# A change to a kernel

A Trainium2 kernel in Tile for eight cores. Each change is traced through the code before it is run; then its result is given, and at the end why.

## The inputs

From the reference program:

~~~python
kernel_name = 'mk_seq_postln_d2_jaxref_r8_3bbc88'
~~~

The reference program's inputs, by name, type and shape, before any split over the cores:

~~~text
L0_attn_x: bfloat16 [4, 1024, 256]
L0_attn_slope_rate: bfloat16 [16, 1, 1]
L0_attn_W_qkvu: bfloat16 [1024, 256]
L0_attn_W_out: bfloat16 [256, 256]
L0_ffn_w_gate_up: bfloat16 [2048, 256]
L0_ffn_w_proj: bfloat16 [256, 1024]
L1_attn_Wq: bfloat16 [256, 256]
L1_attn_bq: bfloat16 [256]
L1_attn_Wk: bfloat16 [256, 256]
L1_attn_bk: bfloat16 [256]
L1_attn_Wv: bfloat16 [256, 256]
L1_attn_bv: bfloat16 [256]
L1_attn_Wo: bfloat16 [256, 256]
L1_attn_bo: bfloat16 [256]
L1_ffn_W_fc: bfloat16 [1024, 256]
L1_ffn_W_proj: bfloat16 [256, 1024]
~~~

## The kernel

This version passes the check below.

~~~python
from contextlib import ExitStack
import numpy as np
import ml_dtypes
import concourse.bass as bass
import concourse.tile as tile
from concourse import mybir
from concourse.libnrt import (
    PhysicalAddress,
    get_dma_mask_from_physical,
    logical_to_physical_core_id,
)
from concourse.kernels.custom_comms.operand import DstId, remote_transfer
BF = mybir.dt.bfloat16
F32 = mybir.dt.float32
ACT = mybir.ActivationFunctionType
OP = mybir.AluOpType
AX = mybir.AxisListType
GROUPS = [list(range(8))]
CORES = ("core_a", "core_b", "hbm")
def input_shard_spec():
    return {
        "L0_attn_x": (("core_a", "core_b"), None, None),
        "L0_ffn_w_gate_up": (CORES, None),
        "L0_ffn_w_proj": (None, CORES),
        "L1_attn_Wq": (CORES, None),
        "L1_attn_Wk": (CORES, None),
        "L1_attn_Wv": (CORES, None),
        "L1_attn_Wo": (CORES, None),
        "L1_ffn_W_fc": (CORES, None),
        "L1_ffn_W_proj": (None, CORES),
    }
def _consts():
    p = np.arange(128)
    blk = ((p[:, None] // 16) == (p[None, :] // 16)).astype(np.float32)
    half = 8
    inv = (1.0 / (np.float32(10000.0) ** (np.arange(half, dtype=np.float32) / half))).astype(np.float32)
    t = np.arange(1024, dtype=np.float32)
    ang = (t[None, :] * inv[p % 8][:, None]).astype(np.float32)
    cos = np.cos(ang)
    sin = np.sin(ang) * np.where((p % 16) < 8, -1.0, 1.0)[:, None]
    cs = np.stack([cos, sin], axis=1).reshape(128, 2, 2, 512).transpose(2, 0, 1, 3)
    s = p[:, None].astype(np.float32)
    tt = p[None, :].astype(np.float32)
    dist = np.maximum(tt - s, 0.0)
    caus = (tt >= s).astype(np.float32)
    tp1 = np.broadcast_to(tt + 1.0, (128, 128))
    vd = np.stack([127.0 - p] + [511.0 - 128 * c - p for c in range(4)], axis=1)
    f = np.concatenate([dist, tp1, vd, np.full((128, 1), -0.5), blk], axis=1).astype(np.float32)
    h2 = np.stack([np.zeros((128, 1)), np.ones((128, 1))]).astype(np.float32)
    bf = ml_dtypes.bfloat16
    return f, caus.astype(bf), h2, np.ascontiguousarray(cs).astype(bf)
def kernel(tc, ins, outs):
    nc = tc.nc
    out = outs[0]
    cf, cb, chalf, ccs = _consts()
    d_cf = nc.inline_tensor(cf, name="kc_f32")
    d_cb = nc.inline_tensor(cb, name="kc_bf16")
    d_half = nc.inline_tensor(chalf, name="kc_half")
    d_cs = nc.inline_tensor(ccs, name="kc_cs")
    es = ExitStack()
    with es:
        cp = es.enter_context(tc.sbuf_pool(name="cp", bufs=1))
        wk = es.enter_context(tc.sbuf_pool(name="wk", bufs=2))
        ps = es.enter_context(tc.psum_pool(name="ps", bufs=2))
        MB = 3
        pid = nc.sync.partition_id()
        half = pid % 2
        xin = ins["L0_attn_x"]
        slope = ins["L0_attn_slope_rate"]
        wv_ = ins["L0_attn_W_qkvu"].rearrange("(t p) d -> p t d", p=128)
        warm = cp.tile([128, 2], F32, name="warm")
        nc.vector.memset(warm[:], 0.0)
        ones_m = cp.tile([128, 128], BF, name="ones_m")
        nc.vector.memset(ones_m[:], 1.0)
        nc.scalar.activation(warm[:, 1:2], warm[:, 0:1], ACT.Silu)
        wqk = cp.tile([128, 8, 256], BF, name="wqk")
        nc.scalar.dma_start(out=wqk[:, 0:4, :], in_=wv_[:, 0:4, :])
        slb = cp.tile([128, 16], BF, name="slb")
        nc.sync.dma_start(out=slb[:], in_=slope.rearrange("h a b -> (a b) h").to_broadcast([128, 16]))
        x0 = cp.tile([128, 4, 256], BF, name="x0")
        nc.sync.dma_start(
            out=x0[:], in_=xin[0, bass.ds(half * 512, 512), :].rearrange("(c p) d -> p c d", p=128)
        )
        kf = cp.tile([128, cf.shape[1]], F32, name="kf")
        nc.sync.dma_start(out=kf[:], in_=d_cf[:, :])
        nc.scalar.dma_start(out=wqk[:, 4:8, :], in_=wv_[:, 4:8, :])
        wcat = cp.tile([128, 20, 64], BF, name="wcat")
        wcf = wcat[:].rearrange("p a b -> p (a b)")
        nc.scalar.dma_start(out=wcf[:, 0:512].rearrange("p (t d) -> p t d", t=2), in_=ins["L0_ffn_w_gate_up"].rearrange("(t p) d -> p t d", p=128))
        nc.scalar.dma_start(out=wcf[:, 512:768].rearrange("p (t d) -> p t d", t=2), in_=ins["L0_ffn_w_proj"].rearrange("(t p) d -> p t d", p=128))
        slp = cp.tile([128, 2], BF, name="slp")
        for T in range(2):
            nc.sync.dma_start(out=slp[:, T : T + 1], in_=slope[T * 8 : T * 8 + 8, 0, :].unsqueeze(1).to_broadcast([8, 16, 1]))
        xp = cp.tile([128, 4, 256], BF, name="xp")
        nc.sync.dma_start(out=xp[:], in_=xin[0, 0:512, :].rearrange("(c p) d -> p c d", p=128))
        hm = cp.tile([128, 1], F32, name="hm")
        nc.sync.dma_start(out=hm[:], in_=d_half[bass.ds(half, 1), :, :].rearrange("a p f -> p (a f)"))
        wout = cp.tile([128, 2, 256], BF, name="wout")
        nc.sync.dma_start(out=wout[:], in_=ins["L0_attn_W_out"].rearrange("(t p) d -> p t d", p=128))
        wat = cp.tile([128, 256], BF, name="wat")
        for i, nm in enumerate(["Wq", "Wk", "Wv", "Wo"]):
            nc.sync.dma_start(out=wat[32 * i : 32 * i + 32, :], in_=ins["L1_attn_" + nm][:, :])
        nc.sync.dma_start(out=wcf[:, 768:1024], in_=ins["L1_ffn_W_fc"][:, :])
        nc.sync.dma_start(out=wcf[:, 1024:1280].rearrange("p (t d) -> p t d", t=2), in_=ins["L1_ffn_W_proj"].rearrange("(t p) d -> p t d", p=128))
        cs = cp.tile([128, 2, 512], BF, name="cs")
        nc.sync.dma_start(out=cs[:], in_=d_cs[bass.ds(half, 1), :, :, :].rearrange("a p k t -> p (a k) t"))
        ident_t = cp.tile([128, 128], BF, name="ident")
        ident = ident_t[:]
        nc.gpsimd.memset(ident, 1.0)
        nc.gpsimd.affine_select(out=ident, in_=ident, compare_op=OP.is_equal, fill=0.0, base=0, pattern=[[-1, 128]], channel_multiplier=1)
        qM = cp.tile([128, 2, 4, 8, 128], BF, name="qM")
        nc.vector.memset(qM[:, 0].bitcast(F32), 0.0)
        nc.gpsimd.memset(qM[:, 1].bitcast(F32), 0.0)
        qM1 = cp.tile([128, 2, 4, 8, 128], BF, name="qM1")
        nc.gpsimd.memset(qM1[:, 0].bitcast(F32), 0.0)
        nc.vector.memset(qM1[:, 1].bitcast(F32), 0.0)
        brow = cp.tile([128, 6, 256], BF, name="brow")
        nc.gpsimd.memset(brow[:].bitcast(F32), 0.0)
        for i, nm in ((0, "bq"), (2, "bk"), (4, "bv"), (5, "bo")):
            nc.sync.dma_start(out=brow[0:1, i, :], in_=ins["L1_attn_" + nm][:].unsqueeze(0))
        dist = kf[:, 0:128]
        tp1 = kf[:, 128:256]
        vdc = kf[:, 256:261]
        neghalf = kf[:, 261:262]
        blk = kf[:, 262:390]
        def transpose_to(dst, srcs, eng):
            pt = ps.tile([128, 8, 128], BF, name="pt", tag="m", bufs=MB)
            n = len(srcs)
            for i, src in enumerate(srcs):
                nc.tensor.transpose(pt[:, i, :], src, ident)
            if eng == "act":
                nc.scalar.copy(dst, pt[:, 0:n, :])
            else:
                nc.vector.tensor_copy(dst, pt[:, 0:n, :])
        def chunks(t, c):
            return [t[:, c, e * 128 : e * 128 + 128] for e in range(2)]
        FLG = cp.tile([128, 8, 1], F32, name="FLG")
        G1 = cp.tile([128, 8, 768], BF, name="G1")
        G2 = cp.tile([128, 8, 640], BF, name="G2")
        GQ = cp.tile([128, 8, 256], BF, name="GQ")
        kvm = [cp.tile([128, 528], BF, name="kvm%d" % c) for c in range(4)]
        kvr = [cp.tile([128, 528], BF, name="kvr%d" % c) for c in range(4)]
        gas = [cp.tile([128, 8, 256], BF, name="ga%d" % i) for i in range(4)]
        cc = es.enter_context(
            tc.collective(
                replica_groups=GROUPS, shared_outs=[FLG[:], G1[:], G2[:], GQ[:]] + [g[:] for g in kvr] + [g[:] for g in gas], sems=16
            )
        )
        for c in range(4):
            nc.gpsimd.memset(kvm[c][:, 256:528].rearrange("p (h d) -> p h d", d=17)[:, :, 16:17], 1.0)
        man = tc.manual_schedule(engines={mybir.EngineType.PE, mybir.EngineType.Activation, mybir.EngineType.DVE, mybir.EngineType.Pool})
        man.__enter__()
        pw = ps.tile([128, 1, 128], F32, name="pw", tag="m", bufs=MB)
        def keep_busy(n):
            for _ in range(n):
                nc.tensor.matmul(pw[:, 0, 0:128], lhsT=ones_m[:], rhs=ones_m[:], start=True, stop=True)
        keep_busy(30)
        wqT = cp.tile([128, 2, 8, 128], BF, name="wqT")
        xT = cp.tile([128, 2, 4, 128], BF, name="xT")
        xpT = cp.tile([128, 2, 4, 128], BF, name="xpT")
        nsl = cp.tile([128, 16], F32, name="nsl")
        varg = cp.tile([128, 5, 16], F32, name="varg")
        vdec = cp.tile([128, 5, 16], F32, name="vdec")
        gam = cp.tile([128, 2], F32, name="gam")
        nsp = cp.tile([128, 2], F32, name="nsp")
        qdec = cp.tile([128, 2, 128], BF, name="qdec")
        dtab = cp.tile([128, 16, 128], BF, name="dtab")
        nc.vector.tensor_scalar(nsl[:], slb[:], -1.0, None, op0=OP.mult)
        transpose_to(
            wqT[:, :, 0:4, :],
            [wqk[:, t, e * 128 : e * 128 + 128] for e in range(2) for t in range(4)],
            "dve",
        )
        keep_busy(8)
        transpose_to(
            xT[:].rearrange("p e c t -> p (e c) t"),
            [x0[:, c, e * 128 : e * 128 + 128] for e in range(2) for c in range(4)],
            "dve",
        )
        transpose_to(
            wqT[:, :, 4:8, :],
            [wqk[:, t, e * 128 : e * 128 + 128] for e in range(2) for t in range(4, 8)],
            "dve",
        )
        nc.vector.tensor_tensor(
            varg[:], vdc.unsqueeze(2).to_broadcast([128, 5, 16]), nsl[:].unsqueeze(1).to_broadcast([128, 5, 16]), OP.mult
        )
        dargs = []
        for T in range(2):
            darg = wk.tile([128, 8, 128], F32, name="darg", tag="th8")
            nc.gpsimd.tensor_tensor(
                darg[:], dist.unsqueeze(1).to_broadcast([128, 8, 128]), nsl[:, T * 8 : T * 8 + 8].unsqueeze(2).to_broadcast([128, 8, 128]), OP.mult
            )
            nc.gpsimd.affine_select(
                out=darg[:], in_=darg[:], compare_op=OP.is_ge, fill=-1e5, base=0, pattern=[[0, 8], [1, 128]], channel_multiplier=-1
            )
            dargs.append(darg)
        sgn1 = wk.tile([128, 12, 64], BF, name="sgn", tag="ab")
        nc.scalar.activation(sgn1[:], wcat[:, 0:12, :], ACT.Sign)
        xTf = [xT[:, e, :, :].rearrange("p c t -> p (c t)") for e in range(2)]
        qT = cp.tile([128, 2, 512], BF, name="qT")
        kT = cp.tile([128, 2, 512], BF, name="kT")
        for dst, base in ((qT, 0), (kT, 2)):
            pq = ps.tile([128, 2, 512], F32, name="pq", tag="S")
            for T in range(2):
                for e in range(2):
                    nc.tensor.matmul(pq[:, T, :], lhsT=wqT[:, e, base + T, :], rhs=xTf[e], start=(e == 0), stop=(e == 1))
            nc.scalar.activation(dst[:], pq[:], ACT.Silu)
        for h in range(8):
            nc.sync.dma_start(
                out=qM[16 * h : 16 * h + 16, :, :, h, :], in_=qT[16 * h : 16 * h + 16, :, :].rearrange("p T (c t) -> p T c t", c=4)
            )
        transpose_to(
            xpT[:].rearrange("p e c t -> p (e c) t"),
            [xp[:, c, e * 128 : e * 128 + 128] for e in range(2) for c in range(4)],
            "dve",
        )
        nc.vector.tensor_scalar(nsp[:], slp[:], -1.0, None, op0=OP.mult)
        wq = cp.tile([128, 20, 64], BF, name="wq")
        def ternary(lo, hi):
            n = hi - lo
            sgn = sgn1 if lo == 0 else wk.tile([128, n, 64], BF, name="sgn", tag="ab")
            if lo:
                nc.scalar.activation(sgn[:], wcat[:, lo:hi, :], ACT.Sign)
            with nc.allow_low_precision(reason="reference rounds the group scale to bf16"):
                ssum = wk.tile([128, n], F32, name="ssum")
                nc.vector.tensor_reduce(ssum[:], wcat[:, lo:hi, :], axis=AX.X, op=OP.add, apply_absolute_value=True)
                scl = wk.tile([128, n], BF, name="scl")
                nc.vector.tensor_scalar(scl[:], ssum[:], 1.0 / 64.0, 1e-8, op0=OP.mult, op1=OP.max)
                thr = wk.tile([128, n], F32, name="thr")
                nc.vector.tensor_scalar(thr[:], scl[:], 0.5, None, op0=OP.mult)
            def fin():
                gt = wk.tile([128, n, 64], BF, name="gt", tag="h2")
                nc.vector.tensor_tensor(gt[:], wcat[:, lo:hi, :], sgn[:], OP.mult)
                nc.gpsimd.tensor_tensor(sgn[:], sgn[:], scl[:].unsqueeze(2).to_broadcast([128, n, 64]), OP.mult)
                nc.vector.tensor_tensor(gt[:], gt[:], thr[:].unsqueeze(2).to_broadcast([128, n, 64]), OP.is_gt)
                nc.vector.tensor_tensor(wq[:, lo:hi, :], gt[:], sgn[:], OP.mult)
            return fin
        fin1 = ternary(0, 12)
        wqf = wq[:].rearrange("p a b -> p (a b)")
        vus, kts = [], []
        for c in range(4):
            kvu = ps.tile([128, 2, 512], F32, name="kvu", tag="S")
            for e in range(2):
                nc.tensor.matmul(
                    kvu[:, 0, :], lhsT=xT[:, e, c, :], rhs=wqT[:, e, 2:6, :].rearrange("p t o -> p (t o)"), start=(e == 0), stop=(e == 1)
                )
            for e in range(2):
                nc.tensor.matmul(
                    kvu[:, 1, 0:256], lhsT=xT[:, e, c, :], rhs=wqT[:, e, 6:8, :].rearrange("p t o -> p (t o)"), start=(e == 0), stop=(e == 1)
                )
            vu = cp.tile([128, 512], BF, name="vu%d" % c)
            vus.append(vu)
            if c < 3:
                kt = cp.tile([128, 256], BF, name="kt%d" % c)
                nc.scalar.activation(kt[:], kvu[:, 0, 0:256], ACT.Silu)
                kts.append(kt)
            nc.vector.tensor_copy(vu[:], kvu[:].rearrange("p a b -> p (a b)")[:, 256:768])
        pay1 = cp.tile([128, 768], BF, name="pay1")
        pay2 = cp.tile([128, 640], BF, name="pay2")
        payq = cp.tile([128, 4, 2, 32], BF, name="payq")
        kvs = []
        for c in range(4):
            kv = ps.tile([128, 2, 512], F32, name="kvp", tag="S") if c < 2 else ps.tile([128, 1, 512], F32, name="kvp", tag="m", bufs=MB)
            for e in range(2):
                nc.tensor.matmul(
                    kv[:, 0, :], lhsT=xpT[:, e, c, :], rhs=wqT[:, e, 2:6, :].rearrange("p t o -> p (t o)"), start=(e == 0), stop=(e == 1)
                )
            kt = wk.tile([128, 256], BF, name="ktp", bufs=4)
            nc.scalar.activation(kt[:], kv[:, 0, 0:256], ACT.Silu)
            kvs.append((kv, kt))
        fin1()
        fin2 = ternary(12, 20)
        nc.scalar.activation(vdec[:], varg[:], ACT.Exp)
        nc.scalar.activation(gam[:], nsp[:], ACT.Exp, scale=128.0)
        for T in range(2):
            nc.scalar.activation(qdec[:, T, :], tp1, ACT.Exp, scale=nsp[:, T : T + 1])
        for T in range(2):
            nc.scalar.activation(dtab[:, T * 8 : T * 8 + 8, :], dargs[T][:], ACT.Exp)
        for c in range(4):
            kv, kt = kvs[c]
            vt = wk.tile([128, 16, 16], BF, name="vtp", tag="vt", bufs=4)
            nc.vector.tensor_tensor(
                vt[:], kv[:, 0, 256:512].rearrange("p (h d) -> p h d", d=16), vdec[:, 1 + c, :].unsqueeze(2).to_broadcast([128, 16, 16]), OP.mult
            )
            kvs[c] = (kt, vt[:].rearrange("p h d -> p (h d)"))
        transpose_to(
            pay1[:].rearrange("p (a o) -> p a o", o=128),
            [wqf[:, t * 256 + e * 128 : t * 256 + e * 128 + 128] for e in range(2) for t in range(2)]
            + [wqf[:, 512 + t * 128 : 512 + t * 128 + 128] for t in range(2)],
            "dve",
        )
        cc.remote_dma_broadcast_einops(G1[:], pay1[:], remote_sem=cc.sems[0], repeat="R p f -> S p R f")
        su = ps.tile([128, 2, 2, 128], F32, name="su", tag="acc", bufs=1)
        su2 = ps.tile([128, 2, 2, 128], F32, name="su2", tag="m", bufs=MB)
        st_ps = su[:, 0]
        for c in range(4):
            kt, vtf = kvs[c]
            for T in range(2):
                nc.tensor.matmul(
                    st_ps[:, T, :], lhsT=kt[:, T * 128 : T * 128 + 128], rhs=vtf[:, T * 128 : T * 128 + 128],
                    start=(c == 0 and T == 0), stop=(c == 3), skip_group_check=True,
                )
        ups = []
        for c in range(3):
            vt = wk.tile([128, 16, 16], BF, name="vt", bufs=4)
            nc.gpsimd.tensor_tensor(
                vt[:], vus[c][:, 0:256].rearrange("p (h d) -> p h d", d=16), vdec[:, 0, :].unsqueeze(2).to_broadcast([128, 16, 16]), OP.mult
            )
            vtf = vt[:].rearrange("p h d -> p (h d)")
            up = (su[:, 1], su2[:, 0], su2[:, 1])[c]
            for T in range(2):
                nc.tensor.matmul(
                    up[:, T, :], lhsT=kts[c][:, T * 128 : T * 128 + 128], rhs=vtf[:, T * 128 : T * 128 + 128],
                    start=(c == 1 and T == 0), stop=True, skip_group_check=True,
                )
            ups.append(up)
        qd = cp.tile([128, 2, 4, 128], BF, name="qd")
        nc.vector.tensor_tensor(
            qd[:], qT[:].rearrange("p T (c t) -> p T c t", t=128), qdec[:].unsqueeze(2).to_broadcast([128, 2, 4, 128]), OP.mult
        )
        Sf = cp.tile([128, 4, 2, 128], F32, name="Sf")
        Sb = cp.tile([128, 4, 2, 128], BF, name="Sb")
        blk2 = blk.unsqueeze(1).to_broadcast([128, 2, 128])
        nc.vector.tensor_scalar(Sf[:, 0], st_ps, hm[:], None, op0=OP.mult)
        nc.gpsimd.tensor_tensor(Sb[:, 0], Sf[:, 0], blk2, OP.mult)
        for c in range(3):
            for T in range(2):
                nc.vector.scalar_tensor_tensor(
                    Sf[:, c + 1, T, :], Sf[:, c, T, :], gam[:, T : T + 1], ups[c][:, T, :], op0=OP.mult, op1=OP.add
                )
            nc.gpsimd.tensor_tensor(Sb[:, c + 1], Sf[:, c + 1], blk2, OP.mult)
        fin2()
        woT = cp.tile([128, 2, 256], BF, name="woT")
        transpose_to(
            woT[:].rearrange("p e (t o) -> p (e t) o", t=2),
            [wout[:, t, e * 128 : e * 128 + 128] for e in range(2) for t in range(2)],
            "act",
        )
        pt2 = ps.tile([128, 8, 128], BF, name="pt2", tag="m", bufs=MB)
        for e in range(2):
            nc.tensor.transpose(pt2[:, e, :], wat[:, e * 128 : e * 128 + 128], ident)
            nc.tensor.transpose(pt2[:, 2 + e, :], wqf[:, 768 + e * 128 : 768 + e * 128 + 128], ident)
            nc.tensor.transpose(pt2[:, 4 + e, :], wqf[:, 1024 + e * 128 : 1024 + e * 128 + 128], ident)
        for qk in range(2):
            for w in range(2):
                nc.vector.tensor_copy(
                    payq[:, 2 * qk + w].rearrange("p e (h two d) -> p e h two d", two=2, d=8),
                    pt2[:, 0:2, 32 * qk : 32 * qk + 32].rearrange("p e (h two d) -> p e h two d", two=2, d=8)
                    if w == 0
                    else pt2[:, 0:2, 32 * qk : 32 * qk + 32].rearrange("p e (h two d) -> p e h two d", two=2, d=8)[:, :, :, ::-1, :],
                )
        nc.scalar.copy(pay2[:, 0:128].rearrange("p (a o) -> p a o", o=64), pt2[:, 0:2, 64:128])
        nc.scalar.copy(pay2[:, 128:640].rearrange("p (a o) -> p a o", o=128), pt2[:, 2:6, :])
        cc.remote_dma_broadcast_einops(
            GQ[:].rearrange("p a (r f) -> p a r f", f=32), payq[:].rearrange("p i e f -> p (i e) f"),
            remote_sem=cc.sems[10], repeat="R p a f -> S p a R f",
        )
        cc.remote_dma_broadcast_einops(G2[:], pay2[:], remote_sem=cc.sems[1], repeat="R p f -> S p R f")
        for i in (0, 2):
            s4 = brow[0:1, i, :].rearrange("p (h two d) -> p h two d", two=2, d=8)
            d4 = brow[0:1, i + 1, :].rearrange("p (h two d) -> p h two d", two=2, d=8)
            for w in range(2):
                nc.gpsimd.tensor_copy(d4[:, :, w, :], s4[:, :, 1 - w, :])
        man.__exit__(None, None, None)
        def ln_g(y, dst, tag):
            st = wk.tile([128, 6], F32, name="st" + tag)
            nc.vector.bn_stats(st[:], y)
            mv = wk.tile([128, 2], F32, name="mv" + tag)
            nc.vector.bn_aggr(mv[:], st[:])
            yield
            rs = wk.tile([128, 1], F32, name="rs" + tag)
            nc.gpsimd.tensor_scalar(rs[:], mv[:, 1:2], 1e-5, None, op0=OP.add)
            nc.gpsimd.tensor_tensor(rs[:], rs[:], neghalf, OP.pow)
            yield
            nc.vector.tensor_scalar(dst, y, mv[:, 0:1], rs[:], op0=OP.subtract, op1=OP.mult)
        def ln(y, dst, tag):
            for _ in ln_g(y, dst, tag):
                pass
        x1 = cp.tile([128, 4, 256], BF, name="x1")
        x1T = cp.tile([128, 4, 2, 128], BF, name="x1T")
        x2 = cp.tile([128, 4, 256], BF, name="x2")
        x2T = cp.tile([128, 4, 2, 128], BF, name="x2T")
        def l0_attn(c):
            vu = vus[c]
            o_ps = ps.tile([128, 256], F32, name="o_ps", tag="m", bufs=MB)
            for T in range(2):
                at = ps.tile([128, 8, 128], F32, name="at", tag="S")
                for b in range(2):
                    nc.tensor.matmul(
                        at[:, b * 4 : b * 4 + 4, :], lhsT=kT[:, T, c * 128 : c * 128 + 128], rhs=qM[:, T, c, b * 4 : b * 4 + 4, :],
                        start=True, stop=True,
                    )
                yield
                ar = wk.tile([128, 8, 128], BF, name="ar", tag="ar")
                nc.scalar.copy(ar[:], at[:])
                yield
                ab = wk.tile([128, 8, 128], BF, name="ab")
                nc.vector.tensor_tensor(ab[:], ar[:], dtab[:, T * 8 : T * 8 + 8, :], OP.mult)
                yield
                for h in range(8):
                    hh = T * 8 + h
                    nc.tensor.matmul(
                        o_ps[:, hh * 16 : hh * 16 + 16], lhsT=ab[:, h, :], rhs=vu[:, hh * 16 : hh * 16 + 16],
                        start=(hh == 0), stop=False, skip_group_check=True,
                    )
                yield
            for T in range(2):
                nc.tensor.matmul(
                    o_ps[:, T * 128 : T * 128 + 128], lhsT=qd[:, T, c, :], rhs=Sb[:, c, T, :], start=False, stop=(T == 1), skip_group_check=True
                )
            sq = wk.tile([128, 256], F32, name="sq")
            ms = wk.tile([128, 1], F32, name="ms")
            nc.scalar.activation(sq[:], o_ps[:], ACT.Square, accum_out=ms[:])
            rr = wk.tile([128, 1], F32, name="rr")
            nc.gpsimd.tensor_scalar(rr[:], ms[:], 1.0 / 256.0, 1e-6, op0=OP.mult, op1=OP.add)
            nc.gpsimd.tensor_tensor(rr[:], rr[:], neghalf, OP.pow)
            gg = wk.tile([128, 256], BF, name="gg")
            nc.vector.tensor_tensor(gg[:], o_ps[:], vu[:, 256:512], OP.mult)
            yield
            gT = wk.tile([128, 2, 128], BF, name="gT")
            transpose_to(gT[:], [gg[:, T * 128 : T * 128 + 128] for T in range(2)], "act")
            yield
            yp = ps.tile([128, 256], F32, name="yp", tag="m", bufs=MB)
            for T in range(2):
                nc.tensor.matmul(yp[:], lhsT=gT[:, T, :], rhs=woT[:, T, :], start=(T == 0), stop=(T == 1))
            yield
            y = wk.tile([128, 256], F32, name="y", tag="y")
            nc.vector.scalar_tensor_tensor(y[:], yp[:], rr[:], x0[:, c, :], op0=OP.mult, op1=OP.add)
            yield from ln_g(y[:], x1[:, c, :], "a")
            yield
            transpose_to(x1T[:, c], chunks(x1, c), "act")
        def proj_res(h, w, resid, dst, tag):
            h2 = wk.tile([128, 8, 128], BF, name="h2", tag="h2")
            for q in range(2):
                hq = h[:, q * 4 : q * 4 + 4, :]
                if tag == "b":
                    nc.scalar.activation(h2[:, q * 4 : q * 4 + 4, :], hq, ACT.Square)
                elif tag == "e" and q == 1:
                    nc.scalar.activation(h2[:, 4:8, :], hq, ACT.Square)
                elif q == 0 and tag != "e":
                    nc.gpsimd.tensor_tensor(h2[:, 0:4, :], hq, hq, OP.mult)
                else:
                    nc.vector.tensor_tensor(h2[:, q * 4 : q * 4 + 4, :], hq, hq, OP.mult)
            yp = ps.tile([128, 257], F32, name="ypp", tag="m", bufs=MB)
            for i in range(8):
                nc.tensor.matmul(yp[:, 0:256], lhsT=h[:, i, :], rhs=w(i), start=(i == 0), stop=False, skip_group_check=True)
            yield
            for i in range(8):
                nc.tensor.matmul(yp[:, 256:257], lhsT=h2[:, i, :], rhs=ones_m[:, 0:1], start=False, stop=(i == 7), skip_group_check=True)
            rr = wk.tile([128, 1], F32, name="rr" + tag)
            nc.vector.tensor_scalar(rr[:], yp[:, 256:257], 1.0 / 1024.0, 1.1920929e-07, op0=OP.mult, op1=OP.add)
            nc.gpsimd.tensor_tensor(rr[:], rr[:], neghalf, OP.pow)
            yield
            y = wk.tile([128, 256], F32, name="yq", tag="y")
            nc.vector.scalar_tensor_tensor(y[:], yp[:, 0:256], rr[:], resid, op0=OP.mult, op1=OP.add)
            yield from ln_g(y[:], dst, tag)
        sgs = {}
        def ffn0(c):
            if c == 0:
                cc.wait_inc(cc.sems[0], 16, acquire=[G1[:]])
            hb = wk.tile([128, 8, 128], BF, name="hb", tag="hb")
            for q in range(2):
                gp = ps.tile([128, 2, 4, 128], F32, name="gp", tag="S")
                for w in range(2):
                    for i in range(4):
                        for e in range(2):
                            lo = e * 256 + (i % 2) * 128
                            nc.tensor.matmul(
                                gp[:, w, i, :], lhsT=G1[:, w * 4 + q * 2 + i // 2, lo : lo + 128],
                                rhs=x1T[:, c, e, :], start=(e == 0), stop=(e == 1),
                            )
                yield
                sg = wk.tile([128, 4, 128], BF, name="sg", bufs=3)
                sgs[c] = nc.scalar.activation(sg[:], gp[:, 0], ACT.Silu)
                yield
                nc.vector.tensor_tensor(hb[:, q * 4 : q * 4 + 4, :], sg[:], gp[:, 1], OP.mult)
                yield
            yield from proj_res(hb, lambda i: G1[:, i, 512:768], x1[:, c, :], x2[:, c, :], "b")
            yield
            transpose_to(x2T[:, c], chunks(x2, c), "act")
        def qkv(c):
            if c == 0:
                cc.wait_inc(cc.sems[10], 16, acquire=[GQ[:]])
                cc.wait_inc(cc.sems[1], 16, acquire=[G2[:]])
            vp = ps.tile([128, 256], F32, name="vp", tag="m", bufs=MB)
            for e in range(2):
                nc.tensor.matmul(
                    vp[:].rearrange("p (r f) -> p r f", f=32), lhsT=x2T[:, c, e, :], rhs=G2[:, :, e * 64 : e * 64 + 32],
                    start=(e == 0), stop=False,
                )
            nc.tensor.matmul(vp[:], lhsT=ones_m[:], rhs=brow[:, 4, :], start=False, stop=True)
            yield
            va = kvm[c][:, 256:528].rearrange("p (h d) -> p h d", d=17)
            nc.scalar.copy(va[:, :, 0:16], vp[:].rearrange("p (h d) -> p h d", d=16))
            yield
            for base in (2, 0):
                pq = ps.tile([128, 2, 2, 128], F32, name="pq1", tag="m", bufs=MB)
                for w in range(2):
                    for T in range(2):
                        for e in range(2):
                            nc.tensor.matmul(
                                pq[:, w, T, :], lhsT=GQ[:, (base + w) * 2 + e, T * 128 : T * 128 + 128], rhs=x2T[:, c, e, :],
                                start=(e == 0), stop=False,
                            )
                        nc.tensor.matmul(pq[:, w, T, :], lhsT=brow[:, base + w, T * 128 : T * 128 + 128], rhs=ones_m[:], start=False, stop=True)
                yield
                tb = wk.tile([128, 2, 2, 128], BF, name="tb", tag="tb")
                nc.vector.tensor_tensor(
                    tb[:], pq[:], cs[:, :, c * 128 : c * 128 + 128].unsqueeze(2).to_broadcast([128, 2, 2, 128]), OP.mult
                )
                yield
                if base == 2:
                    nc.gpsimd.tensor_tensor(kvm[c][:, 0:256].rearrange("p (T t) -> p T t", T=2), tb[:, 0], tb[:, 1], OP.add)
                else:
                    q1 = wk.tile([128, 2, 128], BF, name="q1")
                    nc.gpsimd.tensor_tensor(q1[:], tb[:, 0], tb[:, 1], OP.add)
                    for h in range(8):
                        nc.sync.dma_start(out=qM1[16 * h : 16 * h + 16, :, c, h, :], in_=q1[16 * h : 16 * h + 16, :, :])
        def send_kv(c):
            for arm in tc.SwitchCoreId([mybir.EngineType.Pool], n=256):
                lg, n4 = arm.logical, arm.node_id_4 & 1
                r = lg % 8
                dst = logical_to_physical_core_id(lg - r + (r ^ 1), n4, trn_type="TRN2")
                pa = PhysicalAddress.from_phys(dst)
                mask = get_dma_mask_from_physical(arm.pa.phys, dst)
                cc.remote_dma_fused(
                    [
                        remote_transfer(
                            dst_ids=[DstId(rid=pa.rid, pnc=pa.pnc)], dma_engine_mask=mask, remote_sem=cc.sems[2 + c].sem,
                            src=kvm[c][:], dst=kvr[c][:],
                        )
                    ]
                )
                cc.wait_inc(cc.sems[2 + c], bin(mask).count("1"), acquire=[kvr[c][:]])
        dsum = cp.tile([128, 4, 16], F32, name="dsum")
        def send_flags():
            ds = dsum[:].rearrange("p i h -> p (i h)")
            mm = wk.tile([128, 2], F32, name="mm")
            nc.vector.tensor_reduce(mm[:, 0:1], ds, axis=AX.X, op=OP.max)
            nc.vector.tensor_reduce(mm[:, 1:2], ds, axis=AX.X, op=OP.min)
            ok = wk.tile([128, 2], F32, name="ok")
            nc.vector.tensor_scalar(ok[:, 0:1], mm[:, 0:1], 1e25, None, op0=OP.is_lt)
            nc.vector.tensor_scalar(ok[:, 1:2], mm[:, 1:2], 1e-25, None, op0=OP.is_gt)
            okb = wk.tile([128, 1], BF, name="okb")
            nc.vector.tensor_tensor(okb[:], ok[:, 0:1], ok[:, 1:2], OP.mult)
            pf = ps.tile([128, 1], F32, name="pf", tag="acc", bufs=1)
            nc.tensor.matmul(pf[:], lhsT=ones_m[:], rhs=okb[:], start=True, stop=True)
            fl = wk.tile([128, 1], F32, name="fl")
            nc.vector.tensor_copy(fl[:], pf[:])
            cc.remote_dma_broadcast_einops(FLG[:], fl[:], remote_sem=cc.sems[11], repeat="R p f -> S p R f")
            cc.wait_inc(cc.sems[11], 16, acquire=[FLG[:]])
            nc.vector.tensor_reduce(bad_f[:], FLG[:].rearrange("p r f -> p (r f)"), axis=AX.X, op=OP.add)
            nc.vector.tensor_scalar(bad_i[:], bad_f[:], 1023.5, None, op0=OP.is_lt)
        bad_f = cp.tile([128, 1], F32, name="bad_f")
        bad_i = cp.tile([128, 1], mybir.dt.int32, name="bad_i")
        def guarded(i):
            o_ps = ps.tile([128, 16, 17], F32, name="o_g", tag="acc", bufs=1)
            for T in range(2):
                for h in range(8):
                    hh = T * 8 + h
                    sp = ps.tile([128, 8, 128], F32, name="sp", tag="S")
                    for r in range(2):
                        for j in range(4):
                            nc.tensor.matmul(
                                sp[:, r * 4 + j, :], lhsT=qM1[:, T, i, h, :], rhs=(kvr if r else kvm)[j][:, T * 128 : T * 128 + 128],
                                start=True, stop=True,
                            )
                    nm = wk.tile([128, 1], F32, name="nm")
                    nc.vector.tensor_reduce(nm[:], sp[:], axis=AX.XY, op=OP.max)
                    nc.vector.tensor_scalar(nm[:], nm[:], -0.25, None, op0=OP.mult)
                    pb = wk.tile([128, 8, 128], BF, name="pb", bufs=3)
                    nc.scalar.activation(pb[:], sp[:], ACT.Exp, bias=nm[:], scale=0.25)
                    pT = wk.tile([128, 8, 128], BF, name="pT", tag="ar")
                    transpose_to(pT[:], [pb[:, m, :] for m in range(8)], "dve")
                    for r in range(2):
                        for j in range(4):
                            nc.tensor.matmul(
                                o_ps[:, hh, :], lhsT=pT[:, r * 4 + j, :], rhs=(kvr if r else kvm)[j][:, 256 + hh * 17 : 273 + hh * 17],
                                start=(hh == 0 and r == 0 and j == 0), stop=(hh == 15 and r == 1 and j == 3), skip_group_check=True,
                            )
            return o_ps
        def send_again(i, xo):
            ga = GQ[:] if i == 3 else G1[:, :, i * 256 : i * 256 + 256]
            cc.remote_dma_broadcast_einops(ga, xo[:], remote_sem=cc.sems[12 + i], repeat="R p f -> S p R f")
            cc.wait_inc(cc.sems[12 + i], 16, acquire=[ga])
            store(i, ga)
        units = [(i, r, j, T) for i in range(4) for j in range(4) for r in range(2) for T in range(2)]
        no_sync = mybir.DependencyInfo(mybir.DependencyClass.NoSync, mybir.DependencyReason.DATA)
        acc = {}
        def kv_of(u):
            return (kvr if u[1] else kvm)[u[2]]
        def scores(u):
            i, r, j, T = u
            sp = ps.tile([128, 8, 128], F32, name="sp", tag="S")
            for b in range(2):
                nc.tensor.matmul(
                    sp[:, b * 4 : b * 4 + 4, :], lhsT=kv_of(u)[:, T * 128 : T * 128 + 128], rhs=qM1[:, T, i, b * 4 : b * 4 + 4, :],
                    start=True, stop=True,
                )
            pb = wk.tile([128, 8, 128], BF, name="pb", bufs=3)
            e = nc.scalar.activation(pb[:], sp[:], ACT.Exp, scale=0.25)
            tc.add_manual_dep(e.ins, sgs[3].ins.name, no_sync, reason="exps follow the last silu: one table load")
            return pb
        def values(u, pb):
            i, r, j, T = u
            if (r, j, T) == (0, 0, 0):
                acc[i] = ps.tile([128, 16, 17], F32, name="acc", tag="acc", bufs=1)
            for h in range(8):
                hh = T * 8 + h
                nc.tensor.matmul(
                    acc[i][:, hh, :], lhsT=pb[:, h, :], rhs=kv_of(u)[:, 256 + hh * 17 : 273 + hh * 17],
                    start=((r, j) == (0, 0) and hh == 0), stop=((r, j) == (1, 3) and hh == 15), skip_group_check=True,
                )
        def filler(n, last):
            if last:
                pf = ps.tile([128, 1, 128], F32, name="pf", tag="S")
                for _ in range(n):
                    nc.tensor.matmul(pf[:, 0, :], lhsT=ones_m[:], rhs=ones_m[:], start=True, stop=True)
        def post(i, a, send):
            last = i == 3
            rc = wk.tile([128, 16], F32, name="rc")
            nc.vector.reciprocal(rc[:], a[:, :, 16])
            on = wk.tile([128, 256], BF, name="on")
            nc.vector.tensor_tensor(
                on[:].rearrange("p (h d) -> p h d", d=16), a[:, :, 0:16], rc[:].unsqueeze(2).to_broadcast([128, 16, 16]), OP.mult
            )
            nc.vector.tensor_copy(dsum[:, i, :], a[:, :, 16])
            yield
            yield
            onT = wk.tile([128, 2, 128], BF, name="onT")
            transpose_to(onT[:], [on[:, T * 128 : T * 128 + 128] for T in range(2)], "dve")
            filler(6, last)
            yield
            yield
            yp = ps.tile([128, 256], F32, name="yp3", tag="m", bufs=MB)
            for T in range(2):
                nc.tensor.matmul(
                    yp[:].rearrange("p (r f) -> p r f", f=32), lhsT=onT[:, T, :], rhs=G2[:, :, T * 64 + 32 : T * 64 + 64],
                    start=(T == 0), stop=False,
                )
            nc.tensor.matmul(yp[:], lhsT=ones_m[:], rhs=brow[:, 5, :], start=False, stop=True)
            y = wk.tile([128, 256], F32, name="y3", tag="y")
            nc.vector.tensor_tensor(y[:], yp[:], x2[:, i, :], OP.add)
            x3 = wk.tile([128, 256], BF, name="x3")
            filler(30, last)
            for _ in ln_g(y[:], x3[:], "c"):
                yield
                yield
            yield
            yield
            x3T = wk.tile([128, 2, 128], BF, name="x3T")
            transpose_to(x3T[:], [x3[:, e * 128 : e * 128 + 128] for e in range(2)], "dve")
            filler(6, last)
            yield
            yield
            hb = wk.tile([128, 8, 128], BF, name="hb1", tag="hb")
            for q in range(2):
                hp = ps.tile([128, 4, 128], F32, name="hp", tag="m", bufs=MB)
                for k in range(4):
                    for e in range(2):
                        nc.tensor.matmul(
                            hp[:, k, :], lhsT=G2[:, q * 4 + k, 128 + e * 128 : 256 + e * 128], rhs=x3T[:, e, :],
                            start=(e == 0), stop=(e == 1),
                        )
                hr = wk.tile([128, 4, 128], BF, name="hr", tag="ar")
                if last and q == 1:
                    nc.scalar.activation(hr[:], hp[:], ACT.Relu)
                else:
                    nc.vector.tensor_scalar(hr[:], hp[:], 0.0, None, op0=OP.max)
                nc.vector.tensor_tensor(hb[:, q * 4 : q * 4 + 4, :], hr[:], hr[:], OP.mult)
                yield
            yield
            xo = wk.tile([128, 256], BF, name="xo", bufs=4)
            for _ in proj_res(hb, lambda k: G2[:, k, 384:640], x3[:], xo[:], "e" if last else "d"):
                yield
                yield
            send(i, xo)
        def send_out(i, xo):
            ga = gas[i]
            cc.remote_dma_broadcast_einops(ga[:], xo[:], remote_sem=cc.sems[6 + i], repeat="R p f -> S p R f")
            cc.wait_inc(cc.sems[6 + i], 16, acquire=[ga[:]])
            store(i, ga[:])
        def store(i, ga):
            nc.sync.dma_start(out=out.rearrange("b (hh c p) d -> c p (b hh) d", hh=2, p=128)[i], in_=ga)
        def chunk(c):
            yield from l0_attn(c)
            yield from ffn0(c)
            yield from qkv(c)
            send_kv(c)
        with tc.manual_schedule(engines={mybir.EngineType.PE, mybir.EngineType.Activation, mybir.EngineType.DVE, mybir.EngineType.Pool}):
            gens = [chunk(c) for c in range(4)]
            live = [True] * 4
            slot = 0
            LAG = 4
            while any(live):
                for c in range(4):
                    if live[c] and slot >= LAG * c:
                        try:
                            next(gens[c])
                        except StopIteration:
                            live[c] = False
                slot += 1
        with tc.manual_schedule(engines={mybir.EngineType.PE}):
            pbs = [scores(units[0]), scores(units[1])]
            posts = []
            for n, u in enumerate(units):
                if n + 2 < len(units):
                    pbs.append(scores(units[n + 2]))
                values(u, pbs[n])
                pbs[n] = None
                for g in list(posts):
                    if next(g, 0) == 0:
                        posts.remove(g)
                if u[1:] == (1, 3, 1):
                    g = post(u[0], acc[u[0]], send_out)
                    next(g)
                    posts.append(g)
                    if u[0] == 3:
                        send_flags()
            while posts:
                for g in list(posts):
                    if next(g, 0) == 0:
                        posts.remove(g)
        bad = nc.values_load(bad_i[0:1, 0:1], min_val=0, max_val=1)
        with tc.If(bad > 0):
            for i in range(4):
                for _ in post(i, guarded(i), send_again):
                    pass
~~~

## The check

Each version is built for the chip and then run in the instruction-level simulator with its race detector on. The run must end, and the outputs must be finite and agree with the reference within bounds. A version can fail by a data race, a semaphore race, a deadlock, NaN or inf, wrong values, a read of memory that it has not written, or a refusal by the build. The simulator fills memory that was never written with NaN and refuses most reads of bytes that still belong to an earlier tile. Tile gives a tile its slot at its first write; tiles of one tag take their slots in the order in which the code first writes them, while other ready work may be reordered; a deadlock over slots is found when the kernel is built.

## Change 1, to the kernel above

~~~diff
--- before.py
+++ after.py
@@ -692,7 +692,7 @@
             gens = [chunk(c) for c in range(4)]
             live = [True] * 4
             slot = 0
-            LAG = 4
+            LAG = 2
             while any(live):
                 for c in range(4):
                     if live[c] and slot >= LAG * c:
~~~

### Trace

1. The diff has one hunk: `LAG = 4` becomes `LAG = 2` in the loop that advances the four `chunk(c)` generators. Shapes, indices, semaphores and DMAs stay as written. The order in which the chunks' instructions are emitted changes, and with it the number of tiles alive at once under PSUM tags `m` (3 slots) and `S` (2 slots) and the two- and three-slot `wk` tags.

2. The rule for advancing is `if live[c] and slot >= LAG * c: next(gens[c])`, with c = 0 first within a slot. Chunk c therefore runs its segment s at slot 2c + s instead of 4c + s. The loop stands under `tc.manual_schedule` for PE, Activation, DVE and Pool, so those engines are taken to keep the emitted order.

3. Counting yields gives these segments.
   - `l0_attn`: 0 `at`, 1 `ar`, 2 `ab`, 3 the first `o_ps` matmuls, 4 to 7 the same for T=1.
   - Then 8 the `qd` matmuls, `sq` and `gg`; 9 `gT`; 10 `yp`; 11 `y` and statistics; 12 `rs`; 13 `x1`; 14 the `x1T` transpose plus the first `gp`.
   - `ffn0`: 15 `sg`, 16 `hb`, 17 `gp`, 18, 19, 20 `ypp`, 21, 22 `y`, 23, 24.
   - `qkv`: 25 the `x2T` transpose and `vp`, 26, 27 `pq1`, 28, 29 `pq1`, 30, 31 and the send.

4. Do two slots of `S` suffice?
   - `at` lives over segments 0–1 and 4–5. Chunk 0's second one is at slots 4–5, together with chunk 2's first at 4–5: two. Chunks 1 and 3 share 6–7: two.
   - `gp` lives over 14–16 and 17–19. Slot 16 has chunk 0's first, released by its `hb` product before chunk 1 allocates. Slots 17 and 18 hold two: at 18, chunk 1's segment 16 releases before chunk 2's segment 14 writes. At 19, chunk 0 releases before chunk 1's segment 17.
   The count never exceeds two, so this tag closes.

5. Do the `wk` tags suffice? `hb` is written at segment 16 and last read at 20: chunk 0 has slots 16–20 and chunk 1 has 18–22. Chunk 2 starts at 20, after chunk 0's segment 20 in that slot. `rr` runs over 8–11, so chunk 0 (8–11), chunk 1 (10–13) and chunk 2 (from 12) give two at most. `y` runs over 11–13: chunk 0 to 13, chunk 1 from 13, two. No pile-up in these.

6. Does tag `m` suffice with `MB = 3`? `o_ps` is first written at segment 3 (`start=(hh == 0)`). It is last read at segment 8 by `nc.scalar.activation(sq[:], o_ps[:], ...)` and `nc.vector.tensor_tensor(gg[:], o_ps[:], ...)`. The lifetimes are chunk 0: slots 3–8; chunk 1: 5–10; chunk 2: 7–12; chunk 3: 9–14.
   - Slot 7: three `o_ps` are alive (chunks 0, 1, 2), exactly filling the tag.
   - Slot 8: chunk 0's segment 8 releases its own.
   - Slot 9: chunk 0 takes the free slot for `pt` of `gT`, and the ACT copy frees it. Chunk 3's segment 3 then writes its `o_ps`. Chunks 1, 2 and 3 hold all three slots.
   - Slot 10: chunk 0 comes first with segment 10, whose `nc.tensor.matmul(yp[:], lhsT=gT[:, T, :], ...)` is the first write of `yp`, tag `m`. No slot is free.

7. Can one of those slots be freed before that matmul? The earliest is chunk 1's `o_ps`, read by `sq` and `gg` at chunk 1's segment 8. That is also slot 10, but emitted after chunk 0. Those reads need the `qd` matmuls, `nc.tensor.matmul(o_ps[:, T * 128 : ...], lhsT=qd[:, T, c, :], ...)`, which are on PE behind the `yp` matmul. Chunk 2's and chunk 3's need PE work at slots 12 and 14. With PE held in emitted order, `yp` waits for a release that waits on a later PE instruction: a cycle.

8. With a lag of 4 the same count is 3–8, 7–12, 11–16, 15–20: at most two `o_ps` overlap, which leaves a slot for `pt` and `yp`. That fits the passing kernel and confirms the count.

9. Weighing: the cycle in tag `m` is fixed by the emission order and independent of timing. It would be met when slots are assigned, before any data are computed. The semaphore waits are not reached first. The reservation is that the body of `manual_schedule` is not printed. The forecast is a slot deadlock.

Verdict before the run: it deadlocks (chance of passing: 5 in 100).

### Result

The version deadlocked.

~~~text
concourse.bass_interp.DeadlockException: Deadlock detected!
Tile yp_598 (needed by I-599, InstMatmult from kernel.py::426) is waiting for a slot of tag 'm' of pool 'ps' (bufs=3); all of that tag's slots are held by o_ps_492, o_ps_511, o_ps_534.
If the tiles on a line above must be live at the same time, raise bufs= for their tag or give some of them another tag.
Core 0, ins I-600, InstMatmult from kernel.py::426 deadlocked waiting for instruction I-599, InstMatmult from kernel.py::426 to start in instruction I-600
Core 0, ins I-601, InstMatmult from kernel.py::409 deadlocked waiting for instruction I-600, InstMatmult from kernel.py::426 to start in instruction I-601
Core 0, ins I-602, InstMatmult from kernel.py::409 deadlocked waiting for instruction I-601, InstMatmult from kernel.py::409 to start in instruction I-602
Core 0, ins I-605, InstActivation from kernel.py::414 deadlocked waiting for instruction I-602, InstMatmult from kernel.py::409 to complete in instruction I-605
Core 0, ins I-605, InstActivation from kernel.py::414 deadlocked waiting for instruction I-601, InstMatmult from kernel.py::409 to complete in instruction I-605
Core 0, ins I-607, InstTensorScalarPtr from kernel.py::416 deadlocked waiting for instruction I-605, InstActivation from kernel.py::414 to complete in instruction I-607
Core 0, ins I-608, InstTensorTensor from kernel.py::417 deadlocked waiting for instruction I-607, InstTensorScalarPtr from kernel.py::416 to complete in instruction I-608
Core 0, ins I-610, InstTensorTensor from kernel.py::419 deadlocked waiting for instruction I-602, InstMatmult from kernel.py::409 to complete in instruction I-610
Core 0, ins I-610, InstTensorTensor from kernel.py::419 deadlocked waiting for instruction I-605, InstActivation from kernel.py::414 to complete in instruction I-610
Core 0, ins I-610, InstTensorTensor from kernel.py::419 deadlocked waiting for instruction I-6
~~~

## Trying a fix

Steps 6 and 7 found this fault: yp_598, needed by I-599, is chunk 0's projection at slot 10, and o_ps_492, o_ps_511 and o_ps_534 are the o_ps of chunks 1, 2 and 3. I-601 and I-602 are the later qd matmuls.

~~~diff
--- before.py
+++ after.py
@@ -384,5 +384,5 @@
         def l0_attn(c):
             vu = vus[c]
-            o_ps = ps.tile([128, 256], F32, name="o_ps", tag="m", bufs=MB)
+            o_ps = ps.tile([128, 256], F32, name="o_ps", tag="acc" if c in (0, 3) else "m", bufs=1 if c in (0, 3) else MB)
             for T in range(2):
                 at = ps.tile([128, 8, 128], F32, name="at", tag="S")
~~~

The acc slot is idle between su and acc[0]; chunk 0 holds it at slots 3-8, chunk 3 at 9-14. Tag m then peaks at three, at slots 9, 10, 27, 29 and 31, each release emitted before the next allocation. PSUM stays at 3 + 4 + 1 = 8 banks. Recounted S, hb, rr, y and tb stay within two. The risk is an uncounted tile or a second fault in the closer interleaving. Chance of passing: 90 in 100.

The patched version passed the check.

The run confirms that `LAG = 2` builds and passes once chunks 0 and 3 keep `o_ps` in tag `acc`; it was not run on a chip. This cures the fault and keeps the change whole. The one `acc` slot orders chunk 0's first `o_ps` write after the reads of `su`, chunk 3's after chunk 0's `sq` and `gg`, and the first write of `acc[0]` after chunk 3's `sq` and `gg`. By the same count, moving only chunk 1's `o_ps` would serve too, untested.

## Why change 1 failed

A tile takes its slot at its first write, as the check's text says, and holds it until its last read or write. The message shows the second half: the three `o_ps` hold the tag while reads of one of them still wait. Under a fixed engine order, a full tag is safe only if some release needs nothing that stands behind the waiting first write. A release emitted before that write, with no wait on it, meets this. `LAG = 4` protected these lines, with at most two `o_ps` together. The build stops while it is ordering the instructions, so there is no program and nothing reaches a chip.

The trace in hindsight. Steps 6 and 7 decided it: they named the waiting tile, the three holders and the later PE matmuls that alone could free a slot. The recount of segments 0–31, the `S` lifetimes, the `hb`, `rr` and `y` spans and the lag-4 spans agrees with the code.

Steps 2 and 7 rested on the unprinted body of `manual_schedule` keeping emitted order on PE; the message settles that, since the PE instructions wait in order behind the `yp` matmul. The patched version passed with `S` and the `wk` tags unchanged, which fits the counts of steps 4 and 5.

To carry over. When the lag between interleaved generators shrinks under a fixed engine order, list each tag's first-write and last-use slots for all generators, and check that when the tag is full some release can happen without anything that stands behind the next first write.
